# Softmax-weighted 7x7 filtering, GELU with state term, residual and layer norm

A Trainium2 kernel in raw Bass, and a series of changes to it. Each change is traced through the code, then its result is given.

The work is cut into eight units, four images times two row parities, and the `raw0` and `raw1` buffers alternate between units. For each unit the Vector engine builds 21 row steps in the six `R` buffers, and the scalar and Vector engines split eleven of the resulting arrays into high and low fp16 parts in the `V` ring. The tensor engine runs 14 products of 14 steps into `cv`; the scalar engine evacuates them to `ev`, and the Vector engine combines them into logits in `Z`. The previous unit's softmax, filtering, GELU, residual and layer norm are interleaved with these steps, while Pool does cross-partition maxima and runs `sum_rows` and `sum_squares`. Everything is ordered by semaphores with cumulative counts, such as `row_made` (21 per unit), `vhi` and `vlo` (11 per unit) and `z_step` (11 per unit).

## The inputs

The reference program's inputs, by name, type and shape:

~~~text
x: float32 [4, 256, 64, 64]
L0_conv_w1: float32 [128, 256, 7, 7]
L0_conv_b1: float32 [128]
L0_conv_w2: float32 [49, 128, 1, 1]
L0_conv_b2: float32 [49]
L1_conv_A: float32 [32, 32]
L1_conv_Bvec: float32 [32]
L1_conv_Cmat: float32 [32, 256]
L1_conv_D: float32 [256]
L1_conv_ln_w: float32 [256]
L1_conv_ln_b: float32 [256]
~~~

## The kernel

This version passes the check below. Parts that the changes do not touch are left out, as marked.

~~~python
from contextlib import ExitStack
import concourse.bass as bass
from concourse import mybir
F32 = mybir.dt.float32
F16 = mybir.dt.float16
U32 = mybir.dt.uint32
ALU = mybir.AluOpType
ACT = mybir.ActivationFunctionType
AX = mybir.AxisListType.X
ABSMAX = bass.bass_isa.ReduceOp.absmax
P = 128
BATCH, CH, HEIGHT, WIDTH = 4, 256, 64, 64
HALVES = CH // P
MID = 128
K7 = 7
TAPS = K7 * K7
ROWS, COLS = HEIGHT // 2, WIDTH // 2
PAD = 3
PROWS = ROWS + 2 * PAD
V_ORDER = (3, 0, 1, 2, 4, 5, 6)
UNITS = BATCH * 2
TILES = 2 * (ROWS // 4)
BROWS = 4 + 2 * PAD
BANK = 512
LO = 64
STATE = 32
LN_EPS = 1e-5
SEL_TAPS = ((0, 7), (3, 7), (2, 7), (1, 7), (0, 6), (0, 5), (0, 4))
SEL_AT = PAD * COLS + COLS - 1 - PAD
ATT_SCALE = 4096.0
ARRAYS = 11
WIN = ROWS // 4
ARRAY_WINS = (8, 8, 8, 8, 8, 8, 8, 8, 9, 9, 8)
ARRAY_BUFFER = (2, 4, 1, 3, 2, 1, 3, 4, 2, 0, 1)
ARRAY_READY = (5, 8, 9, 10, 13, 15, 16, 18, 21, 17, 20)
ROW_STEPS = 21
RING = 4
SLOT_WINS = (9, 9, 8, 8)
PRODUCTS = ((0, 0, 0, 0, 0), (1, 1, 0, 0, 0), (2, 2, 0, 1, 0), (3, 3, 0, 1, 0),
# ... lines 40 to 42 left out
PRODS = len(PRODUCTS)
STARTS = (0, 2, 4, 6, 8, 11, 12)
STOPS = (1, 3, 5, 7, 10, 11, 13)
FILL_FIRST, FILL_END = (0, 4, 8, 12), (4, 8, 12, 14)
FILL_FREE = (-1, 0, 2, 3)
ARRAY_FIRST = {0: 0, 1: 1, 2: 2, 3: 3, 4: 4, 5: 5, 6: 6, 7: 7, 8: 8, 10: 9, 13: 10}
SLOT_FREE = (-4, -1, 0, -6, 1, 2, 3, 4, 5, 6, 7)
SETS = 13
PROD_STEPS = HALVES * K7
CONV_STEPS = PRODS * PROD_STEPS
ZSTEPS = 11
ESTEPS = 5
X_SCALE = 2.0 ** 11
W_SCALE = 2.0 ** 13
SCALES = 7
QUARTERS = 4
SCAN_STEPS = 6
COMP_ROWS = (4, 6, 5, 0, 2, 1, 3)
TURN_X = (112, 115, 121, 124, 136, 139, 142, 145)
MEAN_0, VARIANCE_0, MEAN_1, VARIANCE_1 = 106, 132, 152, 176
def conv_seq_kernel(nc, x, w1, b1, w2, b2, A, Bvec, Cmat, D, ln_w, ln_b, out):
    with ExitStack() as ctx:
        def sb(name, shape, dt=F32):
            return ctx.enter_context(nc.sbuf_tensor(name, shape, dt))
        def sem(name):
            return ctx.enter_context(nc.semaphore(name))
        xv = x.rearrange("b (h p) (r e) w -> b e h p r w", p=P, e=2)
        ov = out.rearrange("b (h p) (r e) w -> b e h p r w", p=P, e=2)
        id32 = sb("id32", [P, P])
# ... lines 72 to 75 left out
        W = sb("W", [P, 2, HALVES, SETS * K7, TAPS], F16)
# ... lines 77 to 83 left out
        R = [sb(f"R{i}", [P, WIN + 1, HALVES, WIDTH]) for i in range(6)]
        V = [sb(f"V{i}", [P, 2, 2, SLOT_WINS[i], HALVES, COLS], F16) for i in range(RING)]
        Z = sb("Z", [P, WIN, 4, COLS])
# ... lines 87 to 90 left out
        with ExitStack() as early:
            def tmp(name, shape, dt=F32):
                return early.enter_context(nc.sbuf_tensor(name, shape, dt))
            def ptmp(name, shape):
                return early.enter_context(nc.psum_tensor(name, shape, F32))
# ... lines 96 to 111 left out
        XT = sb("XT", [P, 2, TILES, HALVES, P], F16)
        HL = sb("HL", [P, 16, P], F16)
        AT = sb("AT", [P, 2, ROWS + 12, COLS], F16)
# ... lines 115 to 119 left out
        E = chs[:, 0:16 * TAPS].rearrange("p (i k) -> p i k", k=TAPS)
        raw = (raw0, raw1)
        ms = ctx.enter_context(nc.psum_tensor("ms", [P, 2, BANK], F32))
        cv = ctx.enter_context(nc.psum_tensor("cv", [P, 2, BANK], F32))
        wk = ctx.enter_context(nc.psum_tensor("wk", [P, 4, BANK], F32))
# ... lines 125 to 156 left out
        WEIGHT_SOURCE = (("ut", 0, 4, 2), ("ut", 1, 4, 13), ("ut", 2, 4, 3), ("ut", 3, 5, 14),
                         ("ut", 4, 6, 7), ("ut", 5, 7, 18), ("ut", 6, 6, 8), ("ut", 7, 8, 19),
                         ("wc", 4, 9, 0), ("wc", 0, 9, 0), ("wc", 1, 9, 0), ("wc", 6, 3, 0), ("wc", 3, 3, 0))
        ROW_SUMS = 19
# ... lines 161 to 164 left out
        def weight_set(low, h, s):
            return W[:, low, h, s * K7:(s + 1) * K7, :].rearrange("p v k -> p (v k)")
# ... lines 167 to 188 left out
            def unit(n, par, b_load, b_out):
                sp.wait_ge(row_made, ROW_STEPS * (n - 1) + 19)
                sp.wait_ge(xt_done, 8 * n)
                load(n + 1, 1 - par, b_load)
                store(n, par, b_out)
# ... lines 194 to 210 left out
        def _(pool):
            def amax(n, par):
                pool.wait_ge(amax_part, 2 * n + 2)
                nc.gpsimd.partition_all_reduce(aall[:, par, :], amx[:, par, :], P, ABSMAX).then_inc(amax_all, 1)
# ... lines 215 to 225 left out
            def unit(n, par, nxt=True):
                m = n - 1
                sum_rows(m, 0)
                if nxt:
                    amax(n + 1, 1 - par)
                sum_squares(m, 0)
                sum_rows(m, 1)
                sum_squares(m, 1)
                pool.wait_ge(var_done, 2 * n)
            def border(rows):
                for r in (0, PAD + ROWS):
                    nc.gpsimd.memset(rows[:, :, r:r + PAD, :], 0.0).then_inc(s_border, 1)
            def constants():
                for n, t in enumerate((id32, id16)):
                    nc.gpsimd.memset(t[:, :], 0.0).then_inc(s_ident, 1)
                    pool.wait_ge(s_ident, 2 * n + 1)
                    nc.gpsimd.affine_select(out=t[:, :], in_=t[:, :], compare_op=ALU.not_equal, fill=1.0, base=0,
                                            pattern=[[-1, P]], channel_multiplier=1).then_inc(s_ident, 1)
                nc.gpsimd.memset(ones[:, :], 1.0 / CH).then_inc(s_const, 1)
                nc.gpsimd.memset(eps[:, :], LN_EPS).then_inc(s_const, 1)
                border(raw0)
            def selections():
                nc.gpsimd.memset(sel[:, :, :], 0.0).then_inc(s_sel, 1)
                for n, base in enumerate((0, -LO)):
                    pool.wait_ge(s_sel, 7 * n + 1)
                    for s, (v0, v1) in enumerate(SEL_TAPS):
                        v = sel[:, s, SEL_AT:SEL_AT + K7 * COLS].rearrange("p (u c) -> p u c", u=K7)[:, :, v0:v1]
                        nc.gpsimd.affine_select(out=v, in_=v, compare_op=ALU.not_equal, fill=1.0, base=base - v0,
                                                pattern=[[-K7, K7], [-1, v1 - v0]],
                                                channel_multiplier=1).then_inc(s_sel, 1)
            def plus(h, out, a, b, op, after=0):
                if after:
                    pool.wait_ge(s_u, ROW_SUMS * h + after)
                nc.gpsimd.tensor_tensor(out, a, b, op).then_inc(s_u, 1)
            def times(h, out, a, factor, after=0):
                if after:
                    pool.wait_ge(s_u, ROW_SUMS * h + after)
                nc.gpsimd.tensor_scalar(out, a, factor, None, ALU.mult).then_inc(s_u, 1)
            spare = ev[:, 0, 0:K7 * TAPS]
            def row_sums_x(h):
                g, u = lambda r: wc[:, h, r, :], lambda i: ut[:, h, i, :]
                pool.wait_ge(s_wcp, K7 * h + 3)
                plus(h, u(2), g(4), g(6), ALU.add)
                plus(h, u(0), u(2), g(5), ALU.add, after=1)
                plus(h, u(2), u(2), g(5), ALU.subtract)
                times(h, u(6), g(6), 4.0)
                plus(h, u(6), u(6), g(4), ALU.add, after=4)
                times(h, spare, g(5), 2.0)
                plus(h, u(4), u(6), spare, ALU.add, after=6)
                plus(h, u(6), u(6), spare, ALU.subtract)
            def row_sums_even(h):
                g, u = lambda r: wc[:, h, r, :], lambda i: ut[:, h, i, :]
                pool.wait_ge(s_wcp, K7 * h + 5)
                plus(h, u(3), g(0), g(2), ALU.add)
                times(h, u(7), g(2), 4.0)
                plus(h, u(7), u(7), g(0), ALU.add, after=10)
            def row_sums_y(h):
                g, u = lambda r: wc[:, h, r, :], lambda i: ut[:, h, i, :]
                pool.wait_ge(s_wcp, K7 * h + 7)
                plus(h, spare, g(1), g(3), ALU.add)
                plus(h, u(1), u(3), spare, ALU.add, after=12)
                plus(h, u(3), u(3), spare, ALU.subtract)
                times(h, u(5), g(3), 4.0)
                plus(h, u(5), u(5), g(1), ALU.add, after=15)
                times(h, spare, u(5), 2.0, after=16)
                plus(h, u(5), u(7), spare, ALU.add, after=17)
                plus(h, u(7), u(7), spare, ALU.subtract)
            constants()
            row_sums_x(0)
            row_sums_even(0)
            row_sums_y(0)
            selections()
            amax(0, 0)
            row_sums_x(1)
            row_sums_even(1)
            pool.wait_ge(s_wmax, HALVES * K7 + 1)
            nc.gpsimd.partition_all_reduce(wall[:, :], wmax[:, HALVES * K7:], P, ABSMAX).then_inc(s_wall, 1)
            row_sums_y(1)
            pool.wait_ge(s_comp, HALVES * K7)
            border(raw1)
            amax(1, 1)
            for n in range(1, UNITS - 1):
                unit(n, n % 2)
            unit(7, 1, nxt=False)
            for i in range(2):
                pool.wait_ge(o_made, 8 * (UNITS - 1) + 4)
                nc.gpsimd.tensor_tensor(chs[:, i * BANK:(i + 1) * BANK], quarter(o, i, 0), quarter(o, i, 1),
                                        ALU.add).then_inc(q_sum, 1)
        @block.tensor
        def _(pe):
            def conv(n, first, last, cold=False):
                for step in range(first, last):
                    p, h, v = step // PROD_STEPS, step // K7 % HALVES, V_ORDER[step % K7]
                    a, s, t0, half, f = PRODUCTS[p]
                    c0, c1 = max(0, PAD - v), min(COLS, COLS + PAD - v)
                    if step % PROD_STEPS == 0:
                        if p in FILL_FIRST and not (cold and f < 2):
                            pe.wait_ge(z_evac, ESTEPS * n + FILL_FREE[f])
                        if cold:
                            pe.wait_ge(w_low, HALVES * (s + 1))
                        if p in ARRAY_FIRST:
                            pe.wait_ge(vlo, ARRAYS * n + a + 1)
                    for k, (wl, xl) in enumerate(((0, 0), (0, 1), (1, 0))):
                        for w in range(2):
                            bank = cv[LO * w:LO * w + TAPS, f % 2, half * BANK // 2:(half + 1) * BANK // 2]
                            ins = pe.matmul(bank.rearrange("p (t c) -> p t c", c=COLS)[:, :, c0:c1],
                                            W[:, wl, h, s * K7 + v, :],
                                            V[a % RING][:, xl, w, t0:t0 + WIN, h, c0 + v - PAD:c1 + v - PAD],
                                            skip_group_check=True,
                                            start=(p in STARTS and step % PROD_STEPS == 0 and k == 0),
                                            stop=(p in STOPS and step % PROD_STEPS == PROD_STEPS - 1 and k == 2))
                    if step % PROD_STEPS == PROD_STEPS - 1:
                        ins.then_inc(conv_done, 1)
            def turn_logits(m):
                pe.wait_ge(z_step, ZSTEPS * m + ZSTEPS)
                pe.wait_ge(normed, 4 * m + 4)
                for t in range(8):
                    ins = pe.transpose(ms[:, t // 4, (t % 4) * P:(t % 4 + 1) * P],
                                       Z[:, t].rearrange("p k c -> p (k c)"), id32[:, :])
                ins.then_inc(lt_ready, 1)
            def turn_attention(m, g):
                pe.wait_ge(soft, 7 * m + 7)
                for t in range(4):
                    for w in range(2):
                        c = w * 4 * P + t * P
                        ins = pe.transpose(ms16[:, g, c:c + P], HL[:, (4 * g + t) * 2 + w, :], id16[:, :])
                ins.then_inc(ht_ready, 1)
            def spread(m, r):
                if r == 0:
                    pe.wait_ge(at_copy, 2 * m + 2)
                    pe.wait_ge(xt_low, 8 * m + 8)
                if r >= 4:
                    pe.wait_ge(blo, 10 * m + r - 3)
                for c in range(COLS):
                    s = c + 1 if c < PAD else c - COLS + 7 if c >= COLS - PAD else 0
                    f = (BROWS - 1 - r) * COLS + COLS - 1 - c
                    ins = pe.matmul(wk[:, r % 4, c * TILES:(c + 1) * TILES].rearrange("p (w j) -> p w j", w=2),
                                    sel[:, s, f:f + P],
                                    AT[:, :, r:r + 29:4, c], start=True, stop=True)
                ins.then_inc(sel_done, 1)
# ... lines 366 to 392 left out
            def variance(m, q):
# ... lines 394 to 397 left out
                ins.then_inc(var_done, 1)
            def turn_x(n, par, g, cold=False):
                if g < 4 and not cold:
                    pe.wait_ge(o_made, 8 * n - 3 + g)
                if g >= 4:
                    pe.wait_ge(xt_low, 8 * n + g - 3)
                for t in range(2):
                    for h in range(HALVES):
                        w, j = (2 * g + t) // 8, (2 * g + t) % 8
                        c = (t * HALVES + h) * P
                        rows = raw[par][:, h, PAD + 4 * j:PAD + 4 * j + 4, :].rearrange("p r w -> p (r w)")
                        ins = pe.transpose(wk[:, g % 4, c:c + P], rows[:, w:4 * WIDTH:2], id32[:, :])
                ins.then_inc(xt_done, 1)
            def unit(n, par):
                m = n - 1
                conv(n, 0, 6)
                turn_logits(m)
                conv(n, 6, 34)
                turn_attention(m, 0)
                turn_attention(m, 1)
                conv(n, 34, 40)
                for r in range(BROWS):
                    spread(m, r)
                    conv(n, 40 + 4 * r, 44 + 4 * r)
                at = 80
                for y in range(8):
                    apply(m, y)
                    if y == 7:
                        break
                    if at + 4 > MEAN_0 > at:
                        conv(n, at, MEAN_0)
                        mean(m, 0)
                        conv(n, MEAN_0, at + 4)
                    else:
                        conv(n, at, at + 4)
                    at += 4
                for g in range(4):
                    conv(n, at, TURN_X[g])
                    turn_x(n, par, g)
                    at = TURN_X[g]
                conv(n, at, VARIANCE_0)
                variance(m, 0)
                at = VARIANCE_0
                for g in range(4, 8):
                    conv(n, at, TURN_X[g])
                    turn_x(n, par, g)
                    at = TURN_X[g]
                conv(n, at, MEAN_1)
                mean(m, 1)
                conv(n, MEAN_1, VARIANCE_1)
                variance(m, 1)
                conv(n, VARIANCE_1, CONV_STEPS)
# ... lines 450 to 536 left out
        def _(act):
            def v_high(n, par, a, cold=False):
                if not (cold and a < RING):
                    act.wait_ge(conv_done, PRODS * n + SLOT_FREE[a])
                act.wait_ge(row_made, ROW_STEPS * n + ARRAY_READY[a])
                nc.scalar.activation(v_array(a, 0), array(a), ACT.Identity, scale=sc[:, par, 3:4]).then_inc(vhi, 1)
            def products(n, par, f, cold=False):
                half = BANK // 2
                act.wait_ge(conv_done, PRODS * n + FILL_END[f])
                if not (cold and f < 2):
                    act.wait_ge(z_step, ZSTEPS * n + (-1, 0, 2, 8)[f])
                scale = sc[:, par, 4:5]
                if f == 0:
                    nc.scalar.activation(ev[:, 0, 0:half], cv[:, 0, 0:half], ACT.Identity, bias=bias[:, :],
                                         scale=scale).then_inc(z_evac, 1)
                    nc.scalar.activation(ev[:, 0, half:], cv[:, 0, half:], ACT.Identity, scale=scale).then_inc(z_evac, 1)
                else:
                    width = half if f == 3 else BANK
                    nc.scalar.activation(ev[:, f % 2, 0:width], cv[:, f % 2, 0:width], ACT.Identity,
                                         scale=scale).then_inc(z_evac, 1)
# ... lines 557 to 561 left out
            def exponentials(m):
                act.wait_ge(soft, 7 * m + 2)
                nc.scalar.activation(E[:, :, :], E[:, :, :], ACT.Exp).then_inc(exp_done, 1)
            def attention_high(m):
                act.wait_ge(soft, 7 * m + 6)
                nc.scalar.copy(HL[:, :, 0:TAPS], E[:, :, :]).then_inc(hl_hi, 1)
            def turned_attention(m):
                for g in range(2):
                    act.wait_ge(ht_ready, 2 * m + g + 1)
                    nc.scalar.copy(AT[:, :, PAD + 16 * g:PAD + 16 * g + 16, :].rearrange("p w r c -> p w (r c)"),
                                   ms16[:, g, :].rearrange("p (w f) -> p w f", w=2)).then_inc(at_copy, 1)
# ... lines 573 to 595 left out
            def affines(m, q):
                for h in range(HALVES):
                    act.wait_ge(normed, 4 * m + 2 * q + h + 5)
                    nc.scalar.activation(o[:, q, h], o[:, q, h], ACT.Identity, bias=lnb[:, h:h + 1],
                                         scale=lnw[:, h:h + 1]).then_inc(affine, 1)
# ... lines 601 to 604 left out
            def unit(n, par, nxt=True):
                m = n - 1
                products(m, 1 - par, 3)
                exponentials(m)
                v_high(n, par, 2)
                attention_high(m)
                v_high(n, par, 3)
                turned_attention(m)
                band_high(m, (0, 2))
                v_high(n, par, 4)
                band_high(m, (2, 3))
                products(n, par, 0)
                band_high(m, (3, 6))
                v_high(n, par, 5)
                band_high(m, (6, 8))
                v_high(n, par, 6)
                band_high(m, (8, BROWS))
                v_high(n, par, 7)
                gelu(m, 0, 0)
                v_high(n, par, 8)
                gelu(m, 0, 1)
                v_high(n, par, 9)
                gelu(m, 1, 0)
                v_high(n, par, 10)
                gelu(m, 1, 1)
                products(n, par, 1)
                squares(m, 0)
                turned_x(n, par, (0, 4))
                inverse_deviation(m, 0)
                turned_x(n, par, (4, 6))
                affines(m, 0)
                turned_x(n, par, (6, 8))
                squares(m, 1)
                products(n, par, 2)
                inverse_deviation(m, 1)
                if nxt:
                    prepare(n + 1, 1 - par)
                affines(m, 1)
            def weights_high(first, last):
                for h, s, src, scale, step in list(weight_parts())[HALVES * first:HALVES * last]:
                    if step:
                        act.wait_ge(s_u, step)
                    nc.scalar.activation(weight_set(0, h, s), src, ACT.Identity,
                                         scale=wsc[:, scale:scale + 1]).then_inc(w_high, 1)
# ... lines 649 to 661 left out
                act.wait_ge(s_comp, g + 1)
                nc.scalar.copy(wc[:, g // K7, COMP_ROWS[g % K7], :].rearrange("p (v k) -> p v k", v=K7),
                               pcomp[:, g % 3, 0:K7 * P].rearrange("p (v k) -> p v k", v=K7)[:, :, 0:TAPS]
                               ).then_inc(s_wcp, 1)
                if g == 2 * K7 - 2:
                    act.wait_ge(s_w2z, 1)
                    act.wait_ge(s_wcp, g + 1)
                    nc.scalar.copy(cv[:].rearrange("p a b -> p (a b)"),
                                   w2t[:, TAPS:TAPS + 1].broadcast_to([P, 2 * BANK])).then_inc(cv_zeroed, 1)
            act.wait_ge(s_wscale, 11)
            weights_high(0, 1)
            act.wait_ge(scale_steps, 5)
            v_high(0, 0, 0, cold=True)
            weights_high(1, 2)
            v_high(0, 0, 1, cold=True)
            weights_high(2, 3)
            v_high(0, 0, 2, cold=True)
            weights_high(3, 4)
            v_high(0, 0, 3, cold=True)
            weights_high(4, 5)
            v_high(0, 0, 4)
            weights_high(5, 6)
            v_high(0, 0, 5)
            weights_high(6, 8)
            act.wait_ge(s_const, 2)
            act.wait_ge(s_bias, 3)
            act.wait_ge(scale_steps, 7)
            products(0, 0, 0, cold=True)
            v_high(0, 0, 6)
# ... lines 691 to 694 left out
            v_high(0, 0, 9)
            v_high(0, 0, 10)
            products(0, 0, 1, cold=True)
            turned_x(0, 0)
            products(0, 0, 2)
            prepare(1, 1)
            act.wait_ge(late_cleared, 2)
            act.wait_ge(o_free, 64)
            act.preload_act_table_set("natural_log_exp_and_others")
            with nc.scalar.Fori(0, UNITS // 2 - 1) as i:
                unit(2 * i + 1, 1)
                unit(2 * i + 2, 0)
            unit(7, 1, nxt=False)
            m = UNITS - 1
            products(m, 1, 3)
            exponentials(m)
            attention_high(m)
            turned_attention(m)
            band_high(m)
            def last_squares(i):
                for h in range(HALVES):
                    act.wait_ge(q_centred, 2 * i + h + 1)
                    nc.scalar.activation(square_of(i, h), quarter(o, i, h), ACT.Square).then_inc(q_squared, 1)
            def last_rstd(i):
                act.wait_ge(q_var, i + 1)
# ... lines 720 to 745 left out
        def _(dve):
# ... lines 747 to 749 left out
            def u_half(buffer, par, h, j, t0, wins):
                r = 4 * t0 + j
                nc.vector.scalar_tensor_tensor(out=R[buffer][:, 0:wins, h, :], in0=raw[par][:, h, r:r + 4 * wins - 3:4, :],
                                               scalar=-4.0, in1=raw[par][:, h, r + 2:r + 4 * wins - 1:4, :],
                                               op0=ALU.mult, op1=ALU.add).then_inc(row_made, 1)
            def difference(buffer, par, j, to):
                nc.vector.tensor_tensor(R[buffer][:, :, :, :], rows_of(par, to, 9), rows_of(par, j, 9),
                                        ALU.subtract).then_inc(row_made, 1)
            part = lambda b, t0, wins: R[b][:, t0:t0 + wins].rearrange("p t h w -> p (t h w)")
            def plus(n, out, a, b, op, after):
                dve.wait_ge(row_made, ROW_STEPS * n + after)
                nc.vector.tensor_tensor(part(*out), part(*a), part(*b), op).then_inc(row_made, 1)
            def plus_times(n, out, a, factor, b, after):
                dve.wait_ge(row_made, ROW_STEPS * n + after)
                nc.vector.scalar_tensor_tensor(out=part(*out), in0=part(*a), scalar=factor, in1=part(*b), op0=ALU.mult,
                                               op1=ALU.add).then_inc(row_made, 1)
            def make_u1(n, par, first=False):
                if not first:
                    dve.wait_ge(vlo, ARRAYS * n - 1)
                for h in range(HALVES):
                    u_half(0, par, h, 2, 0, 9)
            def make_u0(n, par, first=False):
                if not first:
                    dve.wait_ge(vlo, ARRAYS * n)
                for h in range(HALVES):
                    u_half(1, par, h, 1, 1, 8)
            def make_x1_plus(n, first=False):
                if not first:
                    dve.wait_ge(vlo, ARRAYS * n - 2)
                plus(n, (2, 0, 8), (0, 1, 8), (1, 0, 8), ALU.add, 4)
            def make_u2(n, par, first=False):
                if not first:
                    dve.wait_ge(vlo, ARRAYS * n - 4)
                for h in range(HALVES):
                    u_half(3, par, h, 3, 0, 8)
            def make_y1_plus(n, first=False):
                if not first:
                    dve.wait_ge(vlo, ARRAYS * n - 3)
                plus(n, (4, 0, 8), (3, 0, 8), (0, 0, 8), ALU.add, 7)
            def make_x1_minus(n):
                plus(n, (1, 0, 8), (0, 1, 8), (1, 0, 8), ALU.subtract, 5)
            def make_y1_minus(n):
                plus(n, (3, 0, 8), (3, 0, 8), (0, 0, 8), ALU.subtract, 8)
            def make_c1(n, par, first=False):
                if not first:
                    dve.wait_ge(row_made, ROW_STEPS * n)
                difference(5, par, 2, 4)
            def make_c0(n, par):
                dve.wait_ge(row_made, ROW_STEPS * n + 10)
                difference(0, par, 1, 3)
            def make_x2_plus(n):
                dve.wait_ge(vlo, ARRAYS * n + 1)
                plus_times(n, (2, 0, 8), (0, 1, 8), 2.0, (5, 1, 8), 12)
            def make_c2(n, par):
                dve.wait_ge(vlo, ARRAYS * n + 2)
                difference(4, par, 3, 5)
            def make_y2_plus(n):
                dve.wait_ge(vlo, ARRAYS * n + 3)
                plus_times(n, (1, 0, 8), (5, 0, 8), 2.0, (4, 0, 8), 14)
            def make_x2_minus(n):
                dve.wait_ge(vlo, ARRAYS * n + 4)
                plus_times(n, (3, 0, 8), (0, 1, 8), -2.0, (5, 1, 8), 12)
            def make_q2(n):
                plus_times(n, (0, 0, 9), (0, 0, 9), -4.0, (4, 0, 9), 16)
            def make_y2_minus(n):
                plus_times(n, (4, 0, 8), (5, 0, 8), -2.0, (4, 0, 8), 17)
            def make_w(n, par):
                dve.wait_ge(vlo, ARRAYS * n + 5)
                difference(2, par, 0, 2)
            def make_q1(n):
                dve.wait_ge(vlo, ARRAYS * n + 6)
                plus_times(n, (1, 0, 8), (5, 0, 8), -4.0, (2, 1, 8), 19)
            def make_q3(n):
                plus_times(n, (2, 0, 9), (2, 0, 9), -4.0, (5, 0, 9), 20)
            def v_low(n, par, a):
                dve.wait_ge(vhi, ARRAYS * n + a + 1)
                dve.wait_ge(row_made, ROW_STEPS * n + ARRAY_READY[a])
                nc.vector.scalar_tensor_tensor(out=v_flat(a, 1), in0=array_flat(a), scalar=sc[:, par, 3:4],
                                               in1=v_flat(a, 0), op0=ALU.mult, op1=ALU.subtract).then_inc(vlo, 1)
            def maxima(n, par, h):
                nc.vector.tensor_reduce(amx[:, par, h:h + 1], raw[par][:, h, PAD:PAD + ROWS, :].rearrange("p r w -> p (r w)"),
                                        AX, ALU.max, apply_absolute_value=True).then_inc(amax_part, 1)
            def unit_maximum(n, par, h):
# ... lines 833 to 835 left out
            def scales(n, par):
                dve.wait_ge(amax_all, n + 1)
                s = lambda c, k=1: sc[:, par, c:c + k]
                nc.vector.tensor_scalar(s(0), aall[:, par, 0:1], aall[:, par, 1:2], 1e-30, ALU.max,
                                        ALU.max).then_inc(scale_steps, 1)
                dve.wait_ge(scale_steps, SCALES * n + 1)
                nc.vector.tensor_scalar(s(1).bitcast(U32), s(0).bitcast(U32), 0x7F800000, None,
                                        ALU.bitwise_and).then_inc(scale_steps, 1)
                dve.wait_ge(scale_steps, SCALES * n + 2)
                nc.vector.reciprocal(s(2), s(1)).then_inc(scale_steps, 1)
                nc.vector.tensor_scalar(s(6), s(1), 1 / (X_SCALE * ATT_SCALE), None, ALU.mult).then_inc(scale_steps, 1)
                dve.wait_ge(scale_steps, SCALES * n + 3)
                nc.vector.tensor_scalar(s(3), s(2), X_SCALE, None, ALU.mult).then_inc(scale_steps, 1)
                dve.wait_ge(scale_steps, SCALES * n + 4)
                nc.vector.tensor_scalar(s(7, 2), dcol[:, :], s(6), None, ALU.mult).then_inc(scale_steps, 1)
                dve.wait_ge(scale_steps, SCALES * n + 6)
            def logit_scale(n, par):
                nc.vector.tensor_scalar(sc[:, par, 4:5], sc[:, par, 1:2], winv[:, :], 1 / X_SCALE, ALU.mult,
                                        ALU.mult).then_inc(scale_steps, 1)
            def turned_x_low(n, par, groups=(0, 8)):
                for g in range(*groups):
                    dve.wait_ge(xt_high, 8 * n + g + 1)
                    low, high = (XT[:, l, 2 * g:2 * g + 2].rearrange("p t h c -> p (t h c)") for l in (1, 0))
                    nc.vector.scalar_tensor_tensor(out=low, in0=wk[:, g % 4, :], scalar=sc[:, par, 3:4], in1=high,
                                                   op0=ALU.mult, op1=ALU.subtract).then_inc(xt_low, 1)
            half_of = lambda slot, k: ev[:, slot, k * BANK // 2:(k + 1) * BANK // 2].rearrange("p (t c) -> p t c", c=COLS)
            zrow = lambda k: Z[:, :, k, :]
            def logits_1(n, first=False):
                dve.wait_ge(z_evac, ESTEPS * n + 2)
                if not first:
                    dve.wait_ge(lt_ready, n)
                nc.vector.tensor_tensor(zrow(0), half_of(0, 0), half_of(0, 1), ALU.add).then_inc(z_step, 1)
                nc.vector.tensor_tensor(zrow(1), half_of(0, 0), half_of(0, 1), ALU.subtract).then_inc(z_step, 1)
            def logits_2(n):
                e1a, e1b = half_of(1, 0), half_of(1, 1)
                z = ZSTEPS * n
                dve.wait_ge(z_evac, ESTEPS * n + 3)
                dve.wait_ge(z_step, z + 2)
                nc.vector.tensor_tensor(zrow(2), e1a, e1b, ALU.add).then_inc(z_step, 1)
                nc.vector.tensor_tensor(e1a, e1a, e1b, ALU.subtract).then_inc(z_step, 1)
                dve.wait_ge(z_step, z + 4)
                nc.vector.tensor_tensor(e1b, zrow(0), zrow(2), ALU.add).then_inc(z_step, 1)
                nc.vector.scalar_tensor_tensor(out=zrow(3), in0=e1a, scalar=8.0, in1=zrow(1), op0=ALU.mult,
                                               op1=ALU.add).then_inc(z_step, 1)
                dve.wait_ge(z_step, z + 5)
                nc.vector.scalar_tensor_tensor(out=zrow(2), in0=zrow(2), scalar=4.0, in1=zrow(0), op0=ALU.mult,
                                               op1=ALU.add).then_inc(z_step, 1)
                dve.wait_ge(z_step, z + 6)
                nc.vector.scalar_tensor_tensor(out=zrow(1), in0=e1a, scalar=2.0, in1=zrow(1), op0=ALU.mult,
                                               op1=ALU.add).then_inc(z_step, 1)
            def logits_0(n):
                dve.wait_ge(z_evac, ESTEPS * n + 4)
                dve.wait_ge(z_step, ZSTEPS * n + 8)
                nc.vector.tensor_tensor(zrow(0), half_of(1, 1), half_of(0, 0), ALU.add).then_inc(z_step, 1)
                nc.vector.tensor_tensor(zrow(1), zrow(1), half_of(0, 1), ALU.add).then_inc(z_step, 1)
            def logits_inf(n):
                dve.wait_ge(z_evac, ESTEPS * n + 5)
                dve.wait_ge(z_step, ZSTEPS * n + 10)
                nc.vector.tensor_tensor(zrow(3), zrow(3), half_of(1, 0), ALU.add).then_inc(z_step, 1)
            wide = lambda c: st[:, c, :].unsqueeze(2).broadcast_to([P, 16, TAPS])
            def softmax_shift(m):
# ... lines 897 to 899 left out
                dve.wait_ge(soft, 7 * m + 1)
                nc.vector.tensor_tensor(E[:, :, :], logits, wide(0), ALU.subtract).then_inc(soft, 1)
            def softmax_divide(m):
                dve.wait_ge(exp_done, m + 1)
# ... lines 904 to 906 left out
                dve.wait_ge(soft, 7 * m + 4)
                nc.vector.tensor_scalar(st[:, 3, :], st[:, 2, :], ATT_SCALE, None, ALU.mult).then_inc(soft, 1)
                dve.wait_ge(soft, 7 * m + 5)
                nc.vector.tensor_tensor(E[:, :, :], E[:, :, :], wide(3), ALU.mult).then_inc(soft, 1)
            def attention_low(m):
                dve.wait_ge(hl_hi, m + 1)
                nc.vector.tensor_tensor(HL[:, :, LO:LO + TAPS], E[:, :, :], HL[:, :, 0:TAPS],
                                        ALU.subtract).then_inc(soft, 1)
            def band_low(m, first, last):
                for r in range(first, last):
                    dve.wait_ge(bhi, 10 * m + r + 1)
                    nc.vector.tensor_tensor(band[:, 1, :, r, :], wk[:, r % 4, :].rearrange("p (c t) -> p t c", t=TILES),
                                            band[:, 0, :, r, :], ALU.subtract).then_inc(blo, 1)
            def gelu_args(m, par, q, h):
                for w in range(2):
                    y = 4 * q + 2 * h + w
                    dve.wait_ge(y_done, 8 * m + y + 1)
                    nc.vector.scalar_tensor_tensor(
                        out=tg[:, h, :, w:WIDTH:2], in0=wk[:, y % 4, :].rearrange("p (r c) -> p r c", c=COLS),
                        scalar=sc[:, par, 7 + h:8 + h],
                        in1=yc[:, h, w:WIDTH:2].unsqueeze(1).broadcast_to([P, 16, COLS]),
                        op0=ALU.mult, op1=ALU.add).then_inc(t_made, 1)
            def residual(m, par, q, h):
                dve.wait_ge(gelu_done, 4 * m + 2 * q + h + 1)
                for w in range(2):
                    y = 4 * q + 2 * h + w
                    nc.vector.scalar_tensor_tensor(
                        out=o[:, q, h, :, w:WIDTH:2], in0=wk[:, y % 4, :].rearrange("p (r c) -> p r c", c=COLS),
                        scalar=sc[:, par, 6:7], in1=tg[:, h, :, w:WIDTH:2],
                        op0=ALU.mult, op1=ALU.add).then_inc(o_made, 1)
            flat = lambda a: a.rearrange("p r w -> p (r w)")
            both = ms[:].rearrange("p a b -> p (a b)")
# ... lines 939 to 944 left out
            def normalise(m, q):
                dve.wait_ge(rstd, 2 * m + q + 1)
                dve.wait_ge(sq_made, 4 * m + 2 * q + 2)
                for h in range(HALVES):
                    dve.wait_ge(d_made, 4 * m + 2 * q + h + 1)
                    nc.vector.tensor_tensor(flat(o[:, q, h]), flat(o[:, q, h]), both, ALU.mult).then_inc(normed, 1)
            def unit(n, par, nxt=True):
# ... lines 952 to 1007 left out
                if nxt:
                    make_u1(n + 1, other)
                logits_0(n)
                if nxt:
                    make_u0(n + 1, other)
                    make_x1_plus(n + 1)
                    scales(n + 1, other)
                    logit_scale(n + 1, other)
                    make_u2(n + 1, other)
                    v_low(n + 1, other, 0)
                normalise(m, 1)
                if nxt:
                    make_y1_plus(n + 1)
                    make_x1_minus(n + 1)
                    v_low(n + 1, other, 1)
            def scan_copies(j):
                n = 1 << j
                dve.wait_ge(s_pow, j + 1)
                nc.vector.tensor_scalar(states[:, n:2 * n], pst[0:STATE, 0, 0:n], states[:, n - 1:n], None,
                                        ALU.add).then_inc(s_powc, 1)
                nc.vector.tensor_copy(powA[:, (j + 1) % 2, 0, :], pst[0:STATE, 0, 64:96]).then_inc(s_powc, 1)
                nc.vector.tensor_copy(powA[:, (j + 1) % 2, 1, :], pst[0:STATE, 0, 128:160]).then_inc(s_powc, 1)
                dve.wait_ge(s_powc, 3 * j + 4)
            def composite_max(g):
                dve.wait_ge(s_wcp, g + 1)
                nc.vector.tensor_reduce(wmax[:, g:g + 1], wc[:, g // K7, COMP_ROWS[g % K7], :], AX, ALU.max,
                                        apply_absolute_value=True).then_inc(s_wmax, 1)
            def weight_scales():
                dve.wait_ge(s_wall, 1)
                nc.vector.tensor_scalar(wsc[:, 0:1], wall[:, :], 1e-30, None, ALU.max).then_inc(s_wscale, 1)
                dve.wait_ge(s_wscale, 1)
                nc.vector.tensor_scalar(wsc[:, 1:2].bitcast(U32), wsc[:, 0:1].bitcast(U32), 0x7F800000, None,
                                        ALU.bitwise_and).then_inc(s_wscale, 1)
                dve.wait_ge(s_wscale, 2)
                nc.vector.reciprocal(wsc[:, 2:3], wsc[:, 1:2]).then_inc(s_wscale, 1)
                nc.vector.tensor_scalar(winv[:, :], wsc[:, 1:2], 1 / W_SCALE, None, ALU.mult).then_inc(s_wscale, 1)
                dve.wait_ge(s_wscale, 4)
                for column, factor in enumerate((1.0, -1 / 6, 1 / 6, 1 / 24, 1 / 48, -1 / 48, 0.25), start=3):
                    nc.vector.tensor_scalar(wsc[:, column:column + 1], wsc[:, 2:3], W_SCALE * factor, None,
                                            ALU.mult).then_inc(s_wscale, 1)
                dve.wait_ge(s_wscale, 11)
            def weights_low(first, last):
                for n, (h, s, src, scale, _) in list(enumerate(weight_parts()))[HALVES * first:HALVES * last]:
                    dve.wait_ge(w_high, n + 1)
                    nc.vector.scalar_tensor_tensor(out=weight_set(1, h, s), in0=src, scalar=wsc[:, scale:scale + 1],
                                                   in1=weight_set(0, h, s), op0=ALU.mult,
                                                   op1=ALU.subtract).then_inc(w_low, 1)
            nc.vector.memset(b2col[:, :], 0.0).then_inc(s_b2z, 1)
            nc.vector.memset(w2t[:, :], 0.0).then_inc(s_w2z, 1)
# ... lines 1057 to 1066 left out
            for g in range(K7, 2 * K7):
                composite_max(g)
                if g - K7 < SCAN_STEPS:
                    scan_copies(g - K7)
                if g == K7 + 1:
                    dve.wait_ge(first_in[1], 16)
                    maxima(0, 0, 1)
                    dve.wait_ge(s_border, 2)
                if g == K7 + 2:
                    make_u1(0, 0, first=True)
                if g == K7 + 3:
                    make_u0(0, 0, first=True)
                if g == K7 + 4:
                    make_x1_plus(0, first=True)
                    make_u2(0, 0, first=True)
                if g == K7 + 5:
                    make_y1_plus(0, first=True)
            dve.wait_ge(s_wmax, HALVES * K7)
            nc.vector.tensor_reduce(wmax[:, HALVES * K7:], wmax[:, 0:HALVES * K7], AX, ALU.max).then_inc(s_wmax, 1)
            dve.wait_ge(s_d_in, 32)
            scales(0, 0)
            make_x1_minus(0)
            weight_scales()
            weights_low(0, 1)
            v_low(0, 0, 0)
            weights_low(1, 2)
            v_low(0, 0, 1)
            make_y1_minus(0)
            weights_low(2, 3)
            v_low(0, 0, 2)
            make_c1(0, 0, first=True)
            weights_low(3, 4)
            v_low(0, 0, 3)
            make_c0(0, 0)
            make_x2_plus(0)
            weights_low(4, 5)
            logit_scale(0, 0)
            v_low(0, 0, 4)
            make_c2(0, 0)
            make_y2_plus(0)
# ... lines 1107 to 1199 left out
_INS = ["x", "L0_conv_w1", "L0_conv_b1", "L0_conv_w2", "L0_conv_b2", "L1_conv_A", "L1_conv_Bvec", "L1_conv_Cmat",
        "L1_conv_D", "L1_conv_ln_w", "L1_conv_ln_b"]
_OUT = (BATCH, CH, HEIGHT, WIDTH)
def kernel(**inputs):
# ... lines 1204 to 1208 left out
    for name in _INS:
        a = _np.ascontiguousarray(inputs[name])
        arrays[f"in_{name}_dram"] = a
        args.append(nc.dram_tensor(f"in_{name}_dram", a.shape, mybir.dt.from_np(a.dtype), kind="ExternalInput").ap())
    args.append(nc.dram_tensor("out_0_dram", _OUT, F32, kind="ExternalOutput").ap())
# ... lines 1214 to 1217 left out
~~~

## The check

Each version is built for the chip and then run in the instruction-level simulator with its race detector on. The run must end, and the outputs must be finite and agree with the reference within bounds. A version can fail by a data race (a PSUM bank conflict among them), a semaphore race, a deadlock, NaN or inf, wrong values, a read of memory that it has not written, or a refusal by the build. The simulator fills memory that was never written with NaN and refuses most reads of bytes that still belong to an earlier tile.

## Change 1, to the kernel above

~~~diff
--- before.py
+++ after.py
@@ -304,8 +304,9 @@
             pool.wait_ge(s_comp, HALVES * K7)
             border(raw1)
             amax(1, 1)
-            for n in range(1, UNITS - 1):
-                unit(n, n % 2)
+            with nc.gpsimd.Fori(0, UNITS // 2 - 1) as i:
+                unit(2 * i + 1, 1)
+                unit(2 * i + 2, 0)
             unit(7, 1, nxt=False)
             for i in range(2):
                 pool.wait_ge(o_made, 8 * (UNITS - 1) + 4)
@@ -763,64 +764,45 @@
                 dve.wait_ge(row_made, ROW_STEPS * n + after)
                 nc.vector.scalar_tensor_tensor(out=part(*out), in0=part(*a), scalar=factor, in1=part(*b), op0=ALU.mult,
                                                op1=ALU.add).then_inc(row_made, 1)
-            def make_u1(n, par, first=False):
-                if not first:
-                    dve.wait_ge(vlo, ARRAYS * n - 1)
+            def make_u1(n, par):
                 for h in range(HALVES):
                     u_half(0, par, h, 2, 0, 9)
-            def make_u0(n, par, first=False):
-                if not first:
-                    dve.wait_ge(vlo, ARRAYS * n)
+            def make_u0(n, par):
                 for h in range(HALVES):
                     u_half(1, par, h, 1, 1, 8)
-            def make_x1_plus(n, first=False):
-                if not first:
-                    dve.wait_ge(vlo, ARRAYS * n - 2)
+            def make_x1_plus(n):
                 plus(n, (2, 0, 8), (0, 1, 8), (1, 0, 8), ALU.add, 4)
-            def make_u2(n, par, first=False):
-                if not first:
-                    dve.wait_ge(vlo, ARRAYS * n - 4)
+            def make_u2(n, par):
                 for h in range(HALVES):
                     u_half(3, par, h, 3, 0, 8)
-            def make_y1_plus(n, first=False):
-                if not first:
-                    dve.wait_ge(vlo, ARRAYS * n - 3)
+            def make_y1_plus(n):
                 plus(n, (4, 0, 8), (3, 0, 8), (0, 0, 8), ALU.add, 7)
             def make_x1_minus(n):
-                plus(n, (1, 0, 8), (0, 1, 8), (1, 0, 8), ALU.subtract, 5)
+                plus(n, (1, 0, 8), (0, 1, 8), (1, 0, 8), ALU.subtract, 4)
             def make_y1_minus(n):
-                plus(n, (3, 0, 8), (3, 0, 8), (0, 0, 8), ALU.subtract, 8)
-            def make_c1(n, par, first=False):
-                if not first:
-                    dve.wait_ge(row_made, ROW_STEPS * n)
+                plus(n, (3, 0, 8), (3, 0, 8), (0, 0, 8), ALU.subtract, 7)
+            def make_c1(n, par):
                 difference(5, par, 2, 4)
             def make_c0(n, par):
-                dve.wait_ge(row_made, ROW_STEPS * n + 10)
                 difference(0, par, 1, 3)
             def make_x2_plus(n):
-                dve.wait_ge(vlo, ARRAYS * n + 1)
                 plus_times(n, (2, 0, 8), (0, 1, 8), 2.0, (5, 1, 8), 12)
             def make_c2(n, par):
-                dve.wait_ge(vlo, ARRAYS * n + 2)
                 difference(4, par, 3, 5)
             def make_y2_plus(n):
-                dve.wait_ge(vlo, ARRAYS * n + 3)
                 plus_times(n, (1, 0, 8), (5, 0, 8), 2.0, (4, 0, 8), 14)
             def make_x2_minus(n):
-                dve.wait_ge(vlo, ARRAYS * n + 4)
                 plus_times(n, (3, 0, 8), (0, 1, 8), -2.0, (5, 1, 8), 12)
             def make_q2(n):
-                plus_times(n, (0, 0, 9), (0, 0, 9), -4.0, (4, 0, 9), 16)
+                plus_times(n, (0, 0, 9), (0, 0, 9), -4.0, (4, 0, 9), 14)
             def make_y2_minus(n):
-                plus_times(n, (4, 0, 8), (5, 0, 8), -2.0, (4, 0, 8), 17)
+                plus_times(n, (4, 0, 8), (5, 0, 8), -2.0, (4, 0, 8), 14)
             def make_w(n, par):
-                dve.wait_ge(vlo, ARRAYS * n + 5)
                 difference(2, par, 0, 2)
             def make_q1(n):
-                dve.wait_ge(vlo, ARRAYS * n + 6)
                 plus_times(n, (1, 0, 8), (5, 0, 8), -4.0, (2, 1, 8), 19)
             def make_q3(n):
-                plus_times(n, (2, 0, 9), (2, 0, 9), -4.0, (5, 0, 9), 20)
+                plus_times(n, (2, 0, 9), (2, 0, 9), -4.0, (5, 0, 9), 19)
             def v_low(n, par, a):
                 dve.wait_ge(vhi, ARRAYS * n + a + 1)
                 dve.wait_ge(row_made, ROW_STEPS * n + ARRAY_READY[a])
@@ -873,14 +855,13 @@
                 dve.wait_ge(z_step, z + 2)
                 nc.vector.tensor_tensor(zrow(2), e1a, e1b, ALU.add).then_inc(z_step, 1)
                 nc.vector.tensor_tensor(e1a, e1a, e1b, ALU.subtract).then_inc(z_step, 1)
+                dve.wait_ge(z_step, z + 3)
+                nc.vector.tensor_tensor(e1b, zrow(0), zrow(2), ALU.add).then_inc(z_step, 1)
+                nc.vector.scalar_tensor_tensor(out=zrow(2), in0=zrow(2), scalar=4.0, in1=zrow(0), op0=ALU.mult,
+                                               op1=ALU.add).then_inc(z_step, 1)
                 dve.wait_ge(z_step, z + 4)
-                nc.vector.tensor_tensor(e1b, zrow(0), zrow(2), ALU.add).then_inc(z_step, 1)
                 nc.vector.scalar_tensor_tensor(out=zrow(3), in0=e1a, scalar=8.0, in1=zrow(1), op0=ALU.mult,
                                                op1=ALU.add).then_inc(z_step, 1)
-                dve.wait_ge(z_step, z + 5)
-                nc.vector.scalar_tensor_tensor(out=zrow(2), in0=zrow(2), scalar=4.0, in1=zrow(0), op0=ALU.mult,
-                                               op1=ALU.add).then_inc(z_step, 1)
-                dve.wait_ge(z_step, z + 6)
                 nc.vector.scalar_tensor_tensor(out=zrow(1), in0=e1a, scalar=2.0, in1=zrow(1), op0=ALU.mult,
                                                op1=ALU.add).then_inc(z_step, 1)
             def logits_0(n):
@@ -1073,14 +1054,14 @@
                     maxima(0, 0, 1)
                     dve.wait_ge(s_border, 2)
                 if g == K7 + 2:
-                    make_u1(0, 0, first=True)
+                    make_u1(0, 0)
                 if g == K7 + 3:
-                    make_u0(0, 0, first=True)
+                    make_u0(0, 0)
                 if g == K7 + 4:
-                    make_x1_plus(0, first=True)
-                    make_u2(0, 0, first=True)
+                    make_x1_plus(0)
+                    make_u2(0, 0)
                 if g == K7 + 5:
-                    make_y1_plus(0, first=True)
+                    make_y1_plus(0)
             dve.wait_ge(s_wmax, HALVES * K7)
             nc.vector.tensor_reduce(wmax[:, HALVES * K7:], wmax[:, 0:HALVES * K7], AX, ALU.max).then_inc(s_wmax, 1)
             dve.wait_ge(s_d_in, 32)
@@ -1094,7 +1075,7 @@
             make_y1_minus(0)
             weights_low(2, 3)
             v_low(0, 0, 2)
-            make_c1(0, 0, first=True)
+            make_c1(0, 0)
             weights_low(3, 4)
             v_low(0, 0, 3)
             make_c0(0, 0)
~~~

The change turns Pool's unit loop into a `Fori`, drops the `make_*` waits on `vlo`, lowers several `row_made` thresholds and reorders `logits_2`. Two things are to be checked: whether Pool's counts and parities in the `Fori` equal those of the unrolled loop, and whether every `R` buffer, `e1b` and `zrow(2)` is overwritten only after its last reader and read only after its writer.

Pool's `Fori` runs `UNITS // 2 - 1` = 3 times, giving units 1 to 6. The odd call waits for `amax_part` at 6, 10, 14 and the even call at 8, 12, 16, which is 2*(n+1)+2 for each unit, and the fixed parities equal `n % 2`. That place holds.

In the `row_made` order, `ARRAY_READY` puts `make_x2_minus` at step 16 (array 6, `R[3]`) and `make_q2` at step 17 (array 9, `R[0]`). `make_x2_minus` reads `R[0]` from window 1 on; `make_q2` rewrites all nine windows of `R[0]` in place. Its only wait is now for 14, the step of `make_c2`. That covers its operand `R[4]`, yet leaves step 16 open, so `R[0]` is overwritten with no order after that read.

`logits_2` holds a second fault: `e1b` is overwritten after `z + 3`, while step 4 reads it. In unit 0 it needs `z_evac` at 3, from `products(0, 0, 1, cold=True)`, issued behind `v_high(0, 0, 10)`, which waits for `row_made` 20. The race on `R[0]`, at step 17, is met first.

Verdict: it fails with a data race.

Result: the version failed with a data race.

~~~text
RaceCondition: Single-core race (core 0)
WRITE(R0) without proper synchronization with prior op READ(R0) which is DVE instruction #91, but this WRITE is only synchronized with DVE instructions through #87.
Prior Instruction I-8744 : DVE TensorScalarPtr wait:S[rows_made]>=12 out=[dt.float32@R3_set:[[1152, 128], [1, 1024]]] in=[dt.float32@R0_set+128:[[1152, 128], [1, 1024]], -2, dt.float32@R5_set+128:[[1152, 128], [1, 1024]]] op0=AluOpType.mult reverse0=False op1=AluOpType.add reverse1=False apply_transpose=False is_tensor_scalar_addr=False is_scalar_tensor_tensor=True is_tensor_tensor_scan=False negate_second_output=False  update:S[rows_made]++1
[cut]
~~~

## Change 2, to the kernel above

~~~diff
--- before.py
+++ after.py
@@ -668,13 +668,11 @@
                     act.wait_ge(s_wcp, g + 1)
                     nc.scalar.copy(cv[:].rearrange("p a b -> p (a b)"),
                                    w2t[:, TAPS:TAPS + 1].broadcast_to([P, 2 * BANK])).then_inc(cv_zeroed, 1)
+                    act.wait_ge(scale_steps, 5)
+                    v_high(0, 0, 0, cold=True)
+            v_high(0, 0, 1, cold=True)
             act.wait_ge(s_wscale, 11)
-            weights_high(0, 1)
-            act.wait_ge(scale_steps, 5)
-            v_high(0, 0, 0, cold=True)
-            weights_high(1, 2)
-            v_high(0, 0, 1, cold=True)
-            weights_high(2, 3)
+            weights_high(0, 3)
             v_high(0, 0, 2, cold=True)
             weights_high(3, 4)
             v_high(0, 0, 3, cold=True)
@@ -701,9 +699,8 @@
             act.wait_ge(late_cleared, 2)
             act.wait_ge(o_free, 64)
             act.preload_act_table_set("natural_log_exp_and_others")
-            with nc.scalar.Fori(0, UNITS // 2 - 1) as i:
-                unit(2 * i + 1, 1)
-                unit(2 * i + 2, 0)
+            for n in range(1, UNITS - 1):
+                unit(n, n % 2)
             unit(7, 1, nxt=False)
             m = UNITS - 1
             products(m, 1, 3)
~~~

The change moves the first two cold `v_high` calls ahead of the `s_wscale` wait, the first into the `g` loop, groups `weights_high(0, 3)`, and unrolls the scalar engine's `Fori`. Two things are to be checked: whether `scale_steps` can reach 5 without anything the scalar engine issues after that wait, and whether the unrolled loop issues the same units with the same parities.

`scale_steps` is raised by `scales(0, 0)` on the Vector engine; its fifth increment is the write of `s(3)`. In that queue the call stands behind the loop `for g in range(K7, 2 * K7)`, whose last pass is `composite_max(13)`, waiting for `s_wcp` to reach 14. `s_wcp` gains one per pass of the scalar engine's `g` loop, from the copy into `wc`.

The new wait sits under `if g == 2 * K7 - 2`, which is pass 12, where `act.wait_ge(s_wcp, g + 1)` has just seen 13. The fourteenth copy belongs to pass 13, behind this wait in the scalar engine's own stream. So the scalar engine waits for `scale_steps` 5, the Vector engine stands at `s_wcp` 14 before `scales(0, 0)`, and 14 needs the scalar engine's next pass. Pool joins them: it waits for `s_wmax` at 15, which needs that same `composite_max(13)`.

The unrolled loop issues `unit(n, n % 2)` for 1 to 6, the same units and parities as three passes of `2 * i + 1` and `2 * i + 2`. That place holds, but the engines never reach it: a deadlock.

Verdict: it deadlocks.

Result: the version deadlocked.

~~~text
DeadlockException: Deadlock detected!
simulate(): machine quiescent with 19 timeline(s) still parked — deadlock:
  core 0 I-10253: parked on DeviceAcquire { device: Engine { engine: Pool, component: WAIT_STAGE }, role: OTHER, parts: DeviceParts { mask: 65535, mode: 0 } }
  core 0 I-268: parked on SemWait { wait: SyncWait { sync_type: semaphore, id: 116, ant_name: Some("wmax_steps"), wait_mode: sem_ge_imm, wait_value: Some(15), wait_reg: None }, receive_overhead_ns: 35 }
  core 0 I-270: parked on DeviceAcquire { device: Engine { engine: Pool, component: WAIT_STAGE }, role: OTHER, parts: DeviceParts { mask: 65535, mode: 0 } }
  core 0 I-272: parked on DeviceAcquire { device: Engine { engine: Pool, component: WAIT_STAGE }, role: OTHER, parts: DeviceParts { mask: 65535, mode: 0 } }
[cut]
~~~

## Change 3, to the kernel above

~~~diff
--- before.py
+++ after.py
@@ -304,8 +304,9 @@
             pool.wait_ge(s_comp, HALVES * K7)
             border(raw1)
             amax(1, 1)
-            for n in range(1, UNITS - 1):
-                unit(n, n % 2)
+            with nc.gpsimd.Fori(0, UNITS // 2 - 1) as i:
+                unit(2 * i + 1, 1)
+                unit(2 * i + 2, 0)
             unit(7, 1, nxt=False)
             for i in range(2):
                 pool.wait_ge(o_made, 8 * (UNITS - 1) + 4)
~~~

The change replaces Pool's Python loop over units 1 to 6 with a hardware `Fori` of three iterations, each issuing an odd and an even unit. Two things are to be checked: whether the `amax_part` and `var_done` counts computed from the loop index equal those of the unrolled loop, and whether the fixed parities select the `amx` and `aall` columns that belong to each unit.

The loop bound `UNITS // 2 - 1` is 3, so `i` takes 0, 1, 2, and the calls cover units 1 to 6 in order. In `unit(2 * i + 1, 1)` the call `amax(n + 1, 1 - par)` waits for `amax_part` at 2*(2i+2)+2, which is 6, 10, 14; the even call waits for 8, 12, 16. The unrolled units give 6, 8, 10, 12, 14, 16 in the same sequence. The wait `pool.wait_ge(var_done, 2 * n)` becomes 2, 6, 10 for the odd calls and 4, 8, 12 for the even ones, again 2n. `unit(7, 1, nxt=False)` follows with 14. All these counts are linear in `i`, the form the scalar engine's `Fori` already uses in its waits.

For parity, an odd unit passes `par` 1 and reduces unit n+1, an even number, from `amx[:, 0, :]` into `aall[:, 0, :]`; an even unit uses column 1. That equals `1 - n % 2`. Each call still raises `amax_all` once, so `scales(n, par)`, waiting for `amax_all` at n+1, finds its own unit's column. `sum_rows` and `sum_squares` still receive `m` equal to `n - 1`. The printed counts and columns are unchanged.

Verdict: it passes the check.

Result: the version passed the check.
